# A change to a kernel

A Trainium2 kernel in Tile for eight cores. Each change is traced through the code before it is run; then its result is given, and at the end why.

## The reference

~~~python
import numpy as np
import jax
import jax.numpy as jnp
def _softmax(x, axis=-1):
    return jax.nn.softmax(x, axis=axis)
def _gelu(x):
    return jax.nn.gelu(x, approximate=True)
def _silu(x):
    return jax.nn.silu(x)
def _sigmoid(x):
    return jax.nn.sigmoid(x)
def _layernorm(x, axis=-1, eps=1e-5):
    m = jnp.mean(x, axis=axis, keepdims=True)
    v = jnp.var(x, axis=axis, keepdims=True)
    return (x - m) / jnp.sqrt(v + eps)
def _scatter_add(tgt, idx, src, axis=0):
    return tgt.at[idx].add(src)
def _segment_sum(src, seg, n):
    return jax.ops.segment_sum(src, seg, n)
kernel_name = 'mk_adj_preln_d2_adj_128_f04f2d'
def setup_float32(seed: int = 0):
    np.random.seed(seed)
    _w = jnp.asarray
    def _rec_inputs():
        import jax
        import jax.numpy as jnp
        _gk = jax.random.key(0)
        x = -0.000929 + 1 * jax.random.normal(jax.random.fold_in(_gk, 1), (8192, 128), jnp.float32)
        _w = (1.0 + jnp.arange(8192, dtype=jnp.float32)) ** -0.5
        _w = _w / _w.mean()
        _pij = jnp.clip(0.000976562 * _w[:, None] * _w[None, :], 0.0, 1.0)
        _a = jax.random.uniform(jax.random.fold_in(_gk, 2), (8192, 8192)) < _pij
        _a = jnp.logical_or(_a, jnp.eye(8192, dtype=bool))
        _af = _a.astype(jnp.float32)
        adj = _af
        return x, adj
    x, adj = _rec_inputs()
    def _L0_gnn_setup():
        import jax, jax.numpy as jnp
        import numpy as np
        N, DIN, DOUT = (8192, 128, 128)
        NEG = -9000000000000000.0
        ALPHA = 0.2
        key = jax.random.key(0)
        kx, ka, kw, ks, kr = jax.random.split(key, 5)
        X = jax.random.normal(kx, (N, DIN), dtype=jnp.float32)
        A = (jax.random.uniform(ka, (N, N)) < 0.01).astype(jnp.float32)
        A = A.at[jnp.arange(N), jnp.arange(N)].set(1.0)
        lim_w = float(np.sqrt(6.0 / (DIN + DOUT)))
        W = jax.random.uniform(kw, (DOUT, DIN), jnp.float32, -lim_w, lim_w)
        b = jnp.zeros((DOUT,), jnp.float32)
        lim_a = float(np.sqrt(6.0 / (DOUT + 1)))
        a_s = jax.random.uniform(ks, (DOUT, 1), jnp.float32, -lim_a, lim_a)
        a_r = jax.random.uniform(kr, (DOUT, 1), jnp.float32, -lim_a, lim_a)
        return {'X': X, 'A': A, 'W': W, 'b': b, 'a_s': a_s, 'a_r': a_r}
    _L0_gnn_all = _L0_gnn_setup()
    _L0_gnn_in = {k: v for k, v in _L0_gnn_all.items() if k in ('W', 'b', 'a_s', 'a_r', )}
    del _L0_gnn_all
    def _L1_gnn_setup():
        import jax, jax.numpy as jnp
        import numpy as np
        N = 8192
        F_IN = 128
        F_OUT = 128
        BLOCK = 64
        def _graph_pool(out, adj):
            neg = jnp.asarray(jnp.finfo(out.dtype).min, out.dtype)
            def body(_, adj_blk):
                masked = jnp.where(adj_blk[:, :, None] != 0, out[None, :, :], neg)
                return (None, jnp.max(masked, axis=1))
            _, blocks = jax.lax.scan(body, None, adj.reshape(N // BLOCK, BLOCK, N))
            return blocks.reshape(N, out.shape[-1])
        key = jax.random.key(0)
        k_in, k_adj, k_w, k_b = jax.random.split(key, 4)
        x = jax.random.normal(k_in, (N, F_IN), dtype=jnp.float32)
        adj = (jax.random.uniform(k_adj, (N, N)) < 0.01).astype(jnp.float32)
        adj = adj.at[jnp.arange(N), jnp.arange(N)].set(1.0)
        stdv = 1.0 / np.sqrt(F_OUT)
        weight = jax.random.uniform(k_w, (F_IN, F_OUT), minval=-stdv, maxval=stdv, dtype=jnp.float32)
        bias = jax.random.uniform(k_b, (F_OUT,), minval=-stdv, maxval=stdv, dtype=jnp.float32)
        return {'input': x, 'adj': adj, 'weight': weight, 'bias': bias}
    _L1_gnn_all = _L1_gnn_setup()
    _L1_gnn_in = {k: v for k, v in _L1_gnn_all.items() if k in ('weight', 'bias', )}
    del _L1_gnn_all
    return {
        "x": x,
        "adj": adj,
        "L0_gnn_W": _L0_gnn_in["W"],
        "L0_gnn_b": _L0_gnn_in["b"],
        "L0_gnn_a_s": _L0_gnn_in["a_s"],
        "L0_gnn_a_r": _L0_gnn_in["a_r"],
        "L1_gnn_weight": _L1_gnn_in["weight"],
        "L1_gnn_bias": _L1_gnn_in["bias"],
    }
def reference_float32(x, adj, L0_gnn_W, L0_gnn_b, L0_gnn_a_s, L0_gnn_a_r, L1_gnn_weight, L1_gnn_bias):
    import jax
    import jax.numpy as jnp
    def _L0_gnn_ref(X, A, W, b, a_s, a_r):
        import jax, jax.numpy as jnp
        import numpy as np
        N, DIN, DOUT = (8192, 128, 128)
        NEG = -9000000000000000.0
        ALPHA = 0.2
        H = X @ W.T + b
        s = H @ a_s
        r = H @ a_r
        e = jax.nn.leaky_relu(A * s + A * r.T, negative_slope=ALPHA)
        masked = jnp.where(A > 0, e, NEG)
        att = jax.nn.softmax(masked, axis=1)
        H_out = att @ H
        return H_out
    def _L1_gnn_ref(input, adj, weight, bias):
        import jax, jax.numpy as jnp
        import numpy as np
        N = 8192
        F_IN = 128
        F_OUT = 128
        BLOCK = 64
        def _graph_pool(out, adj):
            neg = jnp.asarray(jnp.finfo(out.dtype).min, out.dtype)
            def body(_, adj_blk):
                masked = jnp.where(adj_blk[:, :, None] != 0, out[None, :, :], neg)
                return (None, jnp.max(masked, axis=1))
            _, blocks = jax.lax.scan(body, None, adj.reshape(N // BLOCK, BLOCK, N))
            return blocks.reshape(N, out.shape[-1])
        h = input @ weight
        out = jnp.maximum(adj @ h + bias, 0.0)
        return _graph_pool(out, adj)
    h = jnp.maximum(_layernorm(x, axis=-1), 0.0)
    x = x + _L0_gnn_ref(h, adj, L0_gnn_W, L0_gnn_b, L0_gnn_a_s, L0_gnn_a_r)
    h = jnp.maximum(_layernorm(x, axis=-1), 0.0)
    x = x + _L1_gnn_ref(h, adj, L1_gnn_weight, L1_gnn_bias)
    return x
_drawn_inputs = setup_float32
def setup_float32(seed=0):
    import zlib
    import numpy as np
    out = dict(_drawn_inputs(seed))
    spreads = {'L0_gnn_b': (0.0, 0.1)}
    factors = {'L0_gnn_a_s': 36.547, 'L1_gnn_bias': 28.415}
    for name, (base, spread) in spreads.items():
        noise = np.random.default_rng([zlib.crc32(name.encode()), seed]).standard_normal(out[name].shape)
        drawn = base * np.exp(spread * noise) if base else spread * noise
        out[name] = jnp.asarray(drawn.astype(out[name].dtype))
    for name, factor in factors.items():
        out[name] = (out[name] * factor).astype(out[name].dtype)
    return out
def setup_inputs():
    return {k: jnp.asarray(v).astype(jnp.bfloat16) for k, v in setup_float32(0).items()}
def reference(**inputs):
    out = reference_float32(**{k: v.astype(jnp.float32) for k, v in inputs.items()})
    return jax.tree.map(lambda v: v.astype(jnp.bfloat16), out)
~~~

## The kernel

This version passes the check below. Parts that the changes do not touch are left out, as marked.

~~~python
from contextlib import ExitStack, nullcontext
import numpy as np
import concourse.bass as bass
from concourse import mybir
from concourse.kernels.custom_comms.mesh import tile_mesh_allgather_device
DT = mybir.dt
BF, F32, I32, U32 = DT.bfloat16, DT.float32, DT.int32, DT.uint32
ALU = mybir.AluOpType
AF = mybir.ActivationFunctionType
AX = mybir.AxisListType
PSUM = bass.MemoryType.PSUM
N, D, NC = 8192, 128, 8
HW = 132
GROUPS = [list(range(8))]
VT = [
# ... lines 16 to 32 left out
EARLY = (1, 2)
PIECES = {1: 0, 3: 2, 5: 4, 6: 6, 7: 7}
KP = 48
# ... lines 36 to 45 left out
def kernel(tc, ins, outs):
# ... lines 47 to 55 left out
    def gather_columns(dst, src):
        tile_mesh_allgather_device(tc, dst, src, "R (k a) t d -> S (a R) k t d", sizes={"k": 8, "a": 16},
                                   replica_groups=GROUPS)
    with ExitStack() as es:
        cst = es.enter_context(tc.tile_pool(name="cst", bufs=1))
        wk = es.enter_context(tc.tile_pool(name="wkX", bufs=1))
        psm = es.enter_context(tc.tile_pool(name="psm", bufs=1, space=PSUM))
        pab = es.enter_context(tc.tile_pool(name="pab", bufs=2, space=PSUM))
        pkw = es.enter_context(tc.tile_pool(name="pkw", bufs=2, space=PSUM))
        esb = es.enter_context(ExitStack())
        big = esb.enter_context(tc.tile_pool(name="big", bufs=1))
        at = [big.tile([128, 4, 64, 128], BF, name=f"at{h}") for h in range(2)]
        esA = esb.enter_context(ExitStack())
        pw = esA.enter_context(tc.tile_pool(name="wkA", bufs=1))
        W = pw.tile([128, D], BF, name="W")
        nc.sync.dma_start(W[:], ins["L0_gnn_W"][:, :])
        asr = pw.tile([128, 3], BF, name="asr")
        nc.sync.dma_start(asr[:, 0:1], ins["L0_gnn_a_s"][:, :])
        nc.sync.dma_start(asr[:, 1:2], ins["L0_gnn_a_r"][:, :])
        nc.sync.dma_start(asr[:, 2:3], ins["L0_gnn_b"][:].unsqueeze(1))
        xo = pw.tile([128, 8, D], BF, name="xo")
        nc.sync.dma_start(xo[:], x_c[bass.ds(pid, 1), :, :].rearrange("c (t p) d -> p (c t) d", p=128))
        W1 = cst.tile([128, D], BF, name="W1")
        nc.sync.dma_start(W1[:], ins["L1_gnn_weight"][:, :])
        bia = cst.tile([128, 1], BF, name="bia")
        nc.sync.dma_start(bia[:], ins["L1_gnn_bias"][:].unsqueeze(1))
        nat = at[1][:, 3, :, :].rearrange("p a b -> p (a b)")
        def transpose_rows(t):
            nc.sync.dma_start_transpose(
                at[t // 4][:, t % 4, :, :], adj_c[bass.ds(pid, 1), t * 128:(t + 1) * 128, :].rearrange("c a j -> (c a) j"))
        nc.sync.dma_start(nat, adj_c[bass.ds(pid, 1), 0:128, :].rearrange("c a j -> (c a) j"))
        for t in EARLY:
            transpose_rows(t)
        idf = pw.tile([128, 128], F32, name="idf")
        nc.vector.memset(idf[:], 1.0)
        nc.gpsimd.affine_select(idf[:], idf[:], pattern=[[-1, 128]], compare_op=ALU.is_equal, fill=0.0,
# ... lines 92 to 99 stand in the diff
        nc.vector.memset(half[:, 0:1], -0.5)
        nc.vector.memset(half[:, 1:2], 0.5)
        neg1 = cst.tile([128, 1], F32, name="neg1")
        nc.vector.memset(neg1[:], -1.0)
        pint = cst.tile([128, 1], I32, name="pint")
        nc.gpsimd.iota(pint[:], pattern=[[0, 1]], base=0, channel_multiplier=1)
        iri = pw.tile([128, 256], I32, name="iri", bufs=1)
# ... lines 107 to 112 stand in the diff
        nc.scalar.copy(Wx[:, 0:128], wtp[:])
        up = psm.tile([128, 2], F32, name="up", tag="sm")
        nc.tensor.matmul(up[:], lhsT=W[:], rhs=asr[:, 0:2], start=True, stop=True)
        us = cst.tile([128, 1], F32, name="us")
        nc.vector.tensor_copy(us[:], up[:, 0:1])
        ur = cst.tile([128, 1], F32, name="ur")
        nc.vector.tensor_copy(ur[:], up[:, 1:2])
        nc.vector.tensor_copy(Wx[:, 128:129], up[:, 1:2])
        bx = cst.tile([1, 129], BF, name="bx")
        bp = psm.tile([1, 128], F32, name="bp", tag="sm")
        nc.tensor.matmul(bp[:], lhsT=asr[:, 2:3], rhs=idb[:], start=True, stop=True)
        nc.vector.tensor_copy(bx[:, 0:128], bp[:])
        cr3 = cst.tile([128, 3], F32, name="cr3")
        asf = cst.tile([128, 3], F32, name="asf")
        nc.vector.tensor_copy(asf[:], asr[:])
        nc.vector.tensor_scalar(cr3[:, 0:2], asf[:, 0:2], asf[:, 2:3], None, ALU.mult)
# ... lines 129 to 135 left out
        nc.vector.tensor_scalar(c3[:, 3:4], c3[:, 2:3], 128.0 * 1.02, None, ALU.mult)
        nc.gpsimd.tensor_tensor(c3[:, 3:4], c3[:, 3:4], half[:, 1:2], ALU.pow)
        nR = cst.tile([128, 4], F32, name="nR")
        nc.vector.tensor_scalar(nR[:, 0:1], c3[:, 3:4], c3[:, 1:2], -1.0, ALU.add, ALU.mult)
        nc.vector.tensor_scalar(nR[:, 1:2], nR[:, 0:1], 0.2, None, ALU.mult)
        nc.vector.tensor_scalar(nR[:, 2:3], nR[:, 0:1], 0.8, None, ALU.mult)
# ... lines 142 to 150 left out
        for v, row in enumerate(VT):
            nc.gpsimd.memset(lim[:, 0, v:v + 1], 128.0 * row[6])
            nc.gpsimd.memset(lim[:, 1, v:v + 1], 128.0 * row[7])
        badi = cst.tile([128, 1], I32, name="badi")
        def layernorm(pool, src, dst, nt):
# ... lines 156 to 162 left out
            nc.vector.tensor_scalar(rs[:], mv[:, :, 1], 1e-5, None, ALU.add)
            nc.gpsimd.tensor_tensor(rs[:], rs[:], half[:, 0:1].to_broadcast([128, nt]), ALU.pow)
            for t in range(nt):
                nc.vector.tensor_scalar(dst[:, t, :], src[:, t, :], mv[:, t, 0:1], rs[:, t:t + 1],
                                        ALU.subtract, ALU.mult)
        x2 = cst.tile([128, 8, D], F32, name="x2")
        nc.scalar.copy(x2[:], xo[:])
        hs = pw.tile([128, 8, HW], BF, name="hs")
        nc.vector.memset(hs[:, :, 128:132], 0.0)
        qr = pw.tile([128, 8, 2], F32, name="qr")
        e_own = cst.tile([128, 8], BF, name="e_own")
        e_bc = cst.tile([128, 128], BF, name="e_bc")
        for g in range(0, 8, 4):
            ho = pw.tile([128, 4, D], F32, name="ho", tag="ho", bufs=2)
            layernorm(pw, xo[:, g:g + 4, :], ho, 4)
            hp_ = pab.tile([128, 4, 128], F32, name="hp_", tag="b")
            for t in range(4):
                nc.tensor.transpose(hp_[:, t, :], ho[:, t, :], idf[:])
            hoB = pw.tile([128, 4, 128], BF, name="hoB", tag="hoB", bufs=2)
            nc.scalar.activation(hoB[:], hp_[:], AF.Relu)
            hoT = pw.tile([128, 4, 128], F32, name="hoT", tag="hoT", bufs=2)
            nc.vector.tensor_scalar(hoT[:], hp_[:], 0.0, None, ALU.max)
            for i in range(0, 4, 2):
                hp = pab.tile([128, 2, 129], F32, name="hp", tag="a")
                for j in range(2):
                    nc.tensor.matmul(hp[:, j, :], lhsT=hoB[:, i + j, :], rhs=Wx[:], start=True, stop=False)
                    nc.tensor.matmul(hp[:, j, :], lhsT=onesb[0:1, :], rhs=bx[:], start=False, stop=True)
                t = g + i
                nc.scalar.activation(qr[:, t:t + 2, 0:1], hp[:, :, 128:129], AF.Exp, bias=nR[:, 1:2], scale=0.2)
                nc.scalar.activation(hs[:, t:t + 2, 129:130], hp[:, :, 128:129], AF.Exp, bias=nR[:, 2:3], scale=0.8)
                for j in range(2):
                    nc.vector.tensor_scalar(hs[:, t + j, 0:128], hp[:, j, 0:128], qr[:, t + j, 0:1], None, ALU.mult)
                nc.vector.tensor_copy(hs[:, t:t + 2, 128:129], qr[:, t:t + 2, 0:1])
            if g == 0:
                sp = psm.tile([128, 128], F32, name="sp", tag="sm")
                nc.tensor.matmul(sp[:], lhsT=us[:].to_broadcast([128, 128]), rhs=hoT[:, 0, :], start=True, stop=True)
                zz = pw.tile([128, 128], F32, name="zz", tag="zz")
                nc.vector.tensor_scalar(zz[:], sp[:], nR[:, 3:4], 60.0, ALU.add, ALU.min)
                nc.scalar.activation(e_bc[:], zz[:], AF.Exp, scale=0.8)
            spo = psm.tile([128, 4], F32, name="spo", tag="sm")
            for t in range(4):
                nc.tensor.matmul(spo[:, t:t + 1], lhsT=hoT[:, t, :], rhs=us[:], start=True, stop=True)
# ... lines 205 to 281 stand in the diff
        esA.close()
        esA = esb.enter_context(ExitStack())
        wl = esA.enter_context(tc.tile_pool(name="wkL", bufs=1))
        rho = wl.tile([128, 8, 8], F32, name="rho")
        nc.scalar.copy(rho[:], Hs[:, :, :, 129])
        h2o = wl.tile([128, 8, D], BF, name="h2o", tag="ho")
        wb = wk.tile([128, 1024], BF, name="wb")
        def add_pos(ps, us, S):
            k, n = 16 // S, len(range(64)[us])
            nc.tensor.matmul(ps, lhsT=onesb[0:1, :], rhs=phi[:, us, :].to_broadcast([1, n, k]), start=True, stop=False)
            nc.tensor.matmul(ps, lhsT=onesb[0:1, :], rhs=plo[:, :, ::S].to_broadcast([1, n, k]), start=False, stop=False)
        def pack(t, h, pos):
            kw = pkw.tile([128, 512], F32, name="kw", tag="kw")
            if pos:
                add_pos(kw[:], slice(h, 64, 2), 1)
            for u in range(32):
                nc.tensor.matmul(kw[:, u * 16:u * 16 + 16], lhsT=at[t // 4][:, t % 4, 2 * u + h, :], rhs=pk[:],
                                 start=not pos, stop=(not pos) or u == 31)
            return kw
# ... lines 301 to 308 left out
        def slots(v, kws):
            t, r0, n, S, Wk, K, lo, hi = VT[v]
            F = 1024 // S
            Wn = Wk or F
            ki = wk.tile([128, Wn, 1], I32, name="ki", tag="ki", bufs=2)
            if Wk:
                ws = wk.tile([128, Wk], F32, name="ws", tag="ws", bufs=2)
                n = Wk // len(kws)
                for h, kw in enumerate(kws):
                    wrk = wk.tile([128, F // len(kws)], F32, name="mr", tag="mrw", bufs=2)
                    top8s(kw(), F // len(kws), n, ws[:, h * n:(h + 1) * n], wrk[:])
# ... lines 320 to 323 left out
            bits = wk.tile([128, Wn, 8], I32, name="bits", tag="bits", bufs=1)
            nc.vector.tensor_tensor(bits[:], ki[:].to_broadcast([128, Wn, 8]), maskc[:].to_broadcast([128, Wn, 8]),
                                    ALU.bitwise_and)
            kp = wk.tile([128, Wn, 1], I32, name="kp", tag="kp", bufs=2)
            nc.vector.tensor_scalar(kp[:], ki[:], 8191, None, ALU.bitwise_and)
            kf = wk.tile([128, Wn, 1], F32, name="kf", tag="kf", bufs=2)
            if S == 1:
                nc.vector.tensor_copy(kf[:], kp[:])
            else:
                nc.vector.tensor_scalar(kf[:], kp[:], hub[v][1][:, 0:1], None, ALU.add)
            tv = wk.tile([128, Wn, 8], F32, name="tv", tag="tv", bufs=1)
            nc.vector.tensor_tensor(tv[:], kf[:].to_broadcast([128, Wn, 8]), tb[:].to_broadcast([128, Wn, 8]), ALU.add)
            kk = wk.tile([128, Wn, 8], F32, name="kk", tag="kk", bufs=2)
            nc.vector.scalar_tensor_tensor(kk[:], bits[:], 1.0, tv[:], ALU.min, ALU.mult)
            vs = wk.tile([128, K], F32, name="vs", tag="vs", bufs=2)
            top8s(kk[:].rearrange("p w b -> p (w b)"), Wn * 8, K, vs[:], None)
            nc.vector.tensor_copy(ovf[:, 5 * v + 2:5 * v + 3], vs[:, K - 1:K])
            return vs
        hub = {}
# ... lines 343 to 359 stand in the diff
            nb = hi - lo
            cnt = wk.tile([128, 1], F32, name="cnt", tag="cnt", bufs=2)
            valid = wk.tile([128, K], F32, name="valid", tag="valid", bufs=2)
            nc.vector.tensor_scalar(valid[:], vs[:], 0.0, 0.0, ALU.is_gt, ALU.add, accum_out=cnt[:])
            cb = wk.tile([128, 1], BF, name="cb", tag="cb", bufs=2)
# ... lines 365 to 372 stand in the diff
            else:
                nc.vector.tensor_scalar(off, op[:], offs[:, v - 1, 3:4], None, ALU.add)
            ti = wk.tile([128, 3, K], I32, name="ti", tag="ti", bufs=2)
            nc.vector.tensor_scalar(ti[:, 0, :], vs[:], -1.0, 0.0, ALU.add, ALU.max)
            nc.vector.tensor_scalar(ti[:, 1, :], ti[:, 0, :], 31, None, ALU.bitwise_and)
            nc.vector.tensor_scalar(ti[:, 2, :], ti[:, 0, :], 5, None, ALU.logical_shift_right)
            Vc = wk.tile([128, 4, K], BF, name="Vc", tag="Vc", bufs=2)
            nc.vector.tensor_copy(Vc[:, 0, :], ti[:, 2, :])
            fl = wk.tile([128, K], F32, name="fl", tag="fl", bufs=2)
            f2 = wk.tile([128, K], F32, name="f2", tag="f2", bufs=2)
            if S == 1:
                nc.vector.tensor_tensor(fl[:], ti[:, 1, :], firstc[:, 0:K], ALU.add)
                nc.vector.tensor_scalar(f2[:], iof1[:, 0:K], cnt[:], None, ALU.is_equal)
            else:
                d = wk.tile([128, 2], F32, name="d", tag="d", bufs=2)
                nc.vector.tensor_scalar(d[:], off[:, 1:3], off[:, 0:1], None, ALU.subtract)
                nc.vector.tensor_scalar(fl[:], iof[:, 0:K], d[:, 0:1], 32.0, ALU.is_equal, ALU.mult)
                nc.vector.tensor_add(fl[:], fl[:], ti[:, 1, :])
                nc.vector.tensor_scalar(f2[:], iof1[:, 0:K], d[:, 1:2], None, ALU.is_equal)
            nc.vector.scalar_tensor_tensor(Vc[:, 1, :], f2[:], 64.0, fl[:], ALU.mult, ALU.add)
            nc.vector.tensor_copy(Vc[:, 2, :], (prow if S == 1 else hub[v][2])[:].to_broadcast([128, K]))
# ... lines 394 to 397 left out
            pi = wk.tile([128, 2, K], I32, name="pi", tag="pi", bufs=2)
            nc.vector.tensor_scalar(pi[:, 0, :], iof[:, 0:K], off[:, 0:1], None, ALU.add)
            nc.vector.tensor_scalar(pi[:, 1, :], pi[:, 0, :], 7, None, ALU.logical_shift_right)
            bk = wk.tile([128, K, 1], BF, name="bk", tag="bk", bufs=2)
            nc.vector.scalar_tensor_tensor(bk[:, :, 0], pi[:, 1, :], float(1 - lo), valid[:], ALU.add, ALU.mult)
            om = wk.tile([128, 1], I32, name="om", tag="om", bufs=2)
            nc.vector.tensor_scalar(om[:], pi[:, 0, 0:1], 127, None, ALU.bitwise_and)
            omf = wk.tile([128, 1], F32, name="omf", tag="omf", bufs=2)
            nc.vector.tensor_copy(omf[:], om[:])
            Z = wk.tile([128, KP + 128], BF, name="Z", tag="Z", bufs=2)
            nc.vector.tensor_scalar(Z[:], zi[:], omf[:], None, ALU.is_equal)
            bo = wk.tile([128, 1, nb, K], BF, name="bo", tag="bo")
            nc.vector.tensor_tensor(bo[:, 0], bk[:].rearrange("p k o -> p o k").to_broadcast([128, nb, K]),
                                    iob1[:, :, 0:nb].rearrange("p o b -> p b o").to_broadcast([128, nb, K]), ALU.is_equal)
            rh = wk.tile([128, nv, nb, K], BF, name="rh", tag="rh")
            spread = nc.vector.tensor_tensor(rh[:], bo[:].to_broadcast([128, nv, nb, K]),
                                    Vc[:, 0:nv, :].unsqueeze(2).to_broadcast([128, nv, nb, K]), ALU.mult)
            if first:
                nc.tensor.matmul(E[:], lhsT=zb[:, 0:128], rhs=zb[:, 0:nv * NB[t]], start=True, stop=False)
            with behind(QUEUE.get((t, "edges"))):
                for k in range(K):
                    placed = nc.tensor.matmul(E[:, :, lo:hi], lhsT=Z[:, KP - k:KP - k + 128], rhs=rh[:, :, :, k],
# ... lines 420 to 434 left out
        def unpack(g):
            a = co[g[0]]
            n = sum(NB[t] for t in g)
            lo = wk.tile([128, 3, n], I32, name="lo", tag="lo", bufs=1)
            nc.vector.tensor_copy(lo[:, 0, :], EE[:, 1, a:a + n])
            nc.vector.tensor_scalar(lo[:, 1, :], lo[:, 0, :], 31, None, ALU.bitwise_and)
            nc.vector.scalar_tensor_tensor(idxa[:, a:a + n], EE[:, 0, a:a + n], 32.0, lo[:, 1, :], ALU.mult, ALU.add)
            nc.vector.tensor_scalar(lo[:, 2, :], lo[:, 0, :], 32, None, ALU.bitwise_and)
            nc.vector.tensor_scalar(nsta[:, a:a + n], lo[:, 2, :], 0.0, None, ALU.is_equal)
            nc.vector.tensor_scalar(lsta[:, a:a + n], lo[:, 0, :], 64.0, None, ALU.is_ge)
        acc = {}
        packed = {}
# ... lines 447 to 450 left out
        def extract(v, between=None):
            t, r0, n, S, Wk, K, lo, hi = VT[v]
            F = 1024 // S
            if S == 1:
                kws = packed.pop(t) if t in packed else [lambda h=h: pack(t, h, True)[:] for h in range(2)]
            else:
                if v == 0:
                    for h in range(2):
                        nc.scalar.copy(wb[:].rearrange("p (u h l) -> p h u l", h=2, l=16)[:, h],
                                       pack(0, h, False)[:].rearrange("p (u l) -> p u l", l=16))
                make_hub(v)
                def hubwords():
                    kw = pkw.tile([128, 512], F32, name="kwh", tag="kw")
                    add_pos(kw[:, 0:F], slice(0, 64), S)
                    wv = wb[:].rearrange("p (w s) -> p s w", s=S)
                    for s in range(S):
                        nc.tensor.matmul(kw[:, 0:F], lhsT=hub[v][0][:, S - s:S - s + 128], rhs=wv[:, s, :],
                                         start=False, stop=s == S - 1)
                    return kw[:, 0:F]
# ... lines 470 to 475 left out
            if S == 1 and t < 7:
                with behind(QUEUE.get((t + 1, "words"))):
                    ahead = [pack(t + 1, h, True)[:] for h in range(2)]
                packed[t + 1] = [lambda kw=kw: kw for kw in ahead]
# ... lines 480 to 488 left out
        def layer1(part, h2s, halves):
            for m, t in enumerate(PARTS[part]):
                for k in range(8):
                    for i in halves:
                        nc.tensor.matmul(o1p[i][:], lhsT=h2s[:, k, m, :], rhs=at[i][:, :, 8 * t + k, :],
                                         start=t == 0 and k == 0, stop=t == 7 and k == 7)
        def layer0_dense():
            num = pab.tile([128, 129], F32, name="num", tag="b")
            for j0 in range(0, 64, 4):
# ... lines 498 to 502 left out
                nc.gpsimd.tensor_tensor(wt[:], T[:], at[0][:, 0, j0:j0 + 4, :], ALU.mult)
                for jt in range(j0, j0 + 4):
                    Hj = Hs[:, jt % 8, jt // 8, 0:129]
                    nc.tensor.matmul(num[:], lhsT=at[0][:, 0, jt, :], rhs=Hj, start=jt == 0, stop=False)
# ... lines 507 to 510 left out
        def residual(t, num):
# ... lines 512 to 514 left out
            nc.scalar.copy(sums[part][:, t - part[0], :], num[:])
        def layer0_sparse(t):
            nb = NB[t]
            num = pab.tile([128, 129], F32, name="nums", tag="a")
            for b0 in range(0, nb, 4):
                g = min(4, nb - b0)
                G = wl.tile([128, 4, HW], BF, name="G", tag="G", bufs=6)
                for b in range(b0, b0 + g):
                    Gb = G[:, b - b0, :]
                    oh = wl.tile([128, 128], BF, name="oh", tag="oh", bufs=14)
                    nc.vector.tensor_scalar(oh[:], iorow[:], rid[t][:, b:b + 1], None, ALU.is_equal)
                    nc.gpsimd.indirect_dma_start(
                        out=Gb, out_offset=None, in_=htab[:, :],
                        in_offset=bass.IndirectOffsetOnAxis(ap=idx[t][:, b:b + 1], axis=0))
# ... lines 529 to 536 left out
        def finish0(part, h2s):
# ... lines 538 to 540 left out
            for t in range(n):
                nc.vector.scalar_tensor_tensor(x2[:, a + t, :], sums[PARTS[part]][:, t, 0:128], rd[:, t, :], x2[:, a + t, :],
                                               ALU.mult, ALU.add)
            hb = wl.tile([128, n, D], BF, name="hb", tag="o1o")
            layernorm(wl, x2[:, a:a + n, :], hb, n)
            for c in range(0, n, 4):
                g = min(4, n - c)
                hop = pab.tile([128, 4, 128], BF, name="hop2", tag="a")
                for t in range(g):
                    nc.tensor.transpose(hop[:, t, :], hb[:, c + t, :], idb[:])
                hT = wl.tile([128, 4, 128], BF, name="hT", tag="hT")
                nc.scalar.activation(hT[:, 0:g, :], hop[:, 0:g, :], AF.Relu)
                h2p = pab.tile([128, 4, 128], F32, name="h2p", tag="a")
                for t in range(g):
                    nc.tensor.matmul(h2p[:, t, :], lhsT=hT[:, t, :], rhs=W1[:], start=True, stop=True)
                nc.scalar.copy(h2o[:, a + c:a + c + g, :], h2p[:, 0:g, :])
            gather_columns(h2s, h2o[:, a:a + n, :])
        def general(ws):
            idg = ws.tile([128, 128], F32, name="idg")
            nc.vector.tensor_copy(idg[:], idb[:])
# ... lines 561 to 567 left out
            for t in range(8):
                ho = ws.tile([128, 1, D], F32, name="ho", tag="ho")
                layernorm(ws, xs[:, t:t + 1, :], ho, 1)
                hop = pab.tile([128, 128], F32, name="hop", tag="a")
# ... lines 572 to 576 left out
                hp = pab.tile([128, 128], F32, name="hp", tag="a")
                nc.tensor.matmul(hp[:], lhsT=hoB[:], rhs=Wx[:, 0:128], start=True, stop=False)
                nc.tensor.matmul(hp[:], lhsT=onesb[0:1, :], rhs=bx[:, 0:128], start=False, stop=True)
                nc.scalar.copy(hg[:, t, 0:128], hp[:])
                sp = pab.tile([128, 128], F32, name="sp", tag="b")
                nc.tensor.matmul(sp[:], lhsT=us[:].to_broadcast([128, 128]), rhs=hoT[:], start=True, stop=True)
                nc.vector.tensor_scalar(s_bc[:, t, :], sp[:], c3[:, 0:1], None, ALU.add)
                so = pab.tile([128, 2], F32, name="so", tag="b")
                nc.tensor.matmul(so[:, 0:1], lhsT=hoT[:], rhs=us[:], start=True, stop=True)
                nc.tensor.matmul(so[:, 1:2], lhsT=hoT[:], rhs=ur[:], start=True, stop=True)
                nc.vector.tensor_scalar(s_own[:, t:t + 1], so[:, 0:1], c3[:, 0:1], None, ALU.add)
                r1 = ws.tile([128, 1], F32, name="r1", tag="r1")
                nc.vector.tensor_scalar(r1[:], so[:, 1:2], c3[:, 1:2], None, ALU.add)
# ... lines 590 to 594 left out
            nc.vector.tensor_tensor(ra[:], Hg[:, :, :, 128], Hg[:, :, :, 129], ALU.add)
            nc.vector.memset(Hg[:, :, :, 128:129], 1.0)
            csp = psm.tile([128, 129], F32, name="csp", tag="sm")
            for jt in range(64):
                nc.tensor.matmul(csp[:], lhsT=onesb[:], rhs=Hg[:, jt % 8, jt // 8, 0:129], start=jt == 0, stop=jt == 63)
# ... lines 600 to 603 left out
            for t in range(8):
                mx = ws.tile([128, 128], F32, name="mx", tag="mx")
                nc.vector.memset(mx[:], -3e30)
                def masked(jt):
                    a = ws.tile([128, 128], F32, name="a", tag="a", bufs=2)
                    nc.vector.tensor_scalar(a[:], at[t // 4][:, t % 4, jt, :], -1.0, 1e30, ALU.add, ALU.mult)
                    return a
                for jt in range(64):
                    a = masked(jt)
                    nc.vector.scalar_tensor_tensor(mx[:], a[:], ra[:, jt % 8, jt // 8:jt // 8 + 1], mx[:], ALU.add, ALU.max)
                mT = pab.tile([128, 128], F32, name="mT", tag="a")
                nc.tensor.transpose(mT[:], mx[:], idg[:])
                mr = ws.tile([128, 3], F32, name="mr_", tag="mr_")
                nc.vector.reduce_max(mr[:, 0:1], mT[:], axis=AX.X)
                nc.vector.tensor_scalar(em[:, t:t + 1], mr[:, 0:1], -1e29, None, ALU.is_lt)
                nc.vector.tensor_scalar(mr[:, 0:1], mr[:, 0:1], s_own[:, t:t + 1], None, ALU.add)
                nc.vector.tensor_scalar(mr[:, 1:2], mr[:, 0:1], 0.2, None, ALU.mult)
# ... lines 621 to 623 left out
                mbp = pab.tile([128, 128], F32, name="mbp", tag="a")
                nc.tensor.transpose(mbp[:], mb[:], idg[:])
                nc.vector.tensor_copy(mb[:], mbp[:])
                num = pab.tile([128, 129], F32, name="numg", tag="b")
                for jt in range(64):
                    a = masked(jt)
                    z = ws.tile([128, 128], F32, name="z", tag="z", bufs=2)
                    nc.vector.tensor_scalar(z[:], s_bc[:, t, :], ra[:, jt % 8, jt // 8:jt // 8 + 1], None, ALU.add)
                    nc.vector.scalar_tensor_tensor(z[:], z[:], 0.2, z[:], ALU.mult, ALU.max)
                    nc.vector.tensor_sub(z[:], z[:], mb[:])
                    nc.vector.tensor_tensor(z[:], z[:], a[:], ALU.add)
# ... lines 635 to 637 left out
                    nc.vector.tensor_tensor(p[:], z[:], at[t // 4][:, t % 4, jt, :], ALU.mult)
                    nc.tensor.matmul(num[:], lhsT=p[:], rhs=Hg[:, jt % 8, jt // 8, 0:129], start=jt == 0, stop=jt == 63)
                nm = ws.tile([128, 129], F32, name="nm", tag="nm")
                nc.vector.scalar_tensor_tensor(nm[:], cs[:], em[:, t:t + 1], num[:], ALU.mult, ALU.add)
                nc.vector.reciprocal(nm[:, 128:129], nm[:, 128:129])
                nc.vector.scalar_tensor_tensor(x2[:, t, :], nm[:, 0:128], nm[:, 128:129], x2[:, t, :], ALU.mult, ALU.add)
                ho = ws.tile([128, 1, D], F32, name="ho", tag="ho")
                layernorm(ws, x2[:, t:t + 1, :], ho, 1)
                hop = pab.tile([128, 128], F32, name="hop", tag="a")
# ... lines 647 to 649 left out
                hp = pab.tile([128, 128], F32, name="hp", tag="a")
                nc.tensor.matmul(hp[:], lhsT=hoB[:], rhs=W1[:], start=True, stop=True)
                nc.scalar.copy(hd[:, t, :], hp[:])
            h2 = big.tile([128, 8, 8, D], BF, name="h2g", tag="hs")
            gather_columns(h2[:], hd[:])
            og = [pab.tile([128, 4, 128], F32, name=f"og{i}", tag="b") for i in range(2)]
            for jt in range(64):
                for i in range(2):
                    nc.tensor.matmul(og[i][:], lhsT=h2[:, jt % 8, jt // 8, :], rhs=at[i][:, :, jt, :],
                                     start=jt == 0, stop=jt == 63)
            for i in range(2):
                oT = ws.tile([128, 4, 128], BF, name="oT", tag="oT")
                nc.scalar.activation(oT[:], og[i][:], AF.Relu, bias=bia_f[:])
                for t in range(4):
                    tp = pab.tile([128, 128], BF, name="tpg", tag="a")
                    nc.tensor.transpose(tp[:], oT[:, t, :], idb[:])
                    nc.vector.tensor_copy(hd[:, 4 * i + t, :], tp[:])
# ... lines 667 to 669 left out
            for t in range(8):
                cols = ws.tile([128, 128], BF, name="cols", tag="cols")
                with tc.For_i(0, 128) as i:
                    m2 = ws.tile([128, 4, D], BF, name="m2", tag="m2")
                    for q in range(4):
                        mk = ws.tile([128, 16, 1], BF, name="mk", tag="mk")
                        nc.vector.tensor_copy(mk[:], at[t // 4][:, t % 4, 16 * q:16 * q + 16, bass.ds(i, 1)])
                        pr = ws.tile([128, 2, 8, D], BF, name="pr", tag="pr")
                        nc.vector.tensor_tensor(pr[:], o1[:, :, 2 * q:2 * q + 2, :].rearrange("p k t d -> p t k d"),
                                                mk[:].rearrange("p (t k) o -> p t k o", k=8).to_broadcast([128, 2, 8, D]), ALU.mult)
                        nc.vector.tensor_reduce(m2[:, q, :], pr[:].rearrange("p t k d -> p d t k"), axis=AX.XY, op=ALU.max)
                    nc.vector.tensor_tensor(m2[:, 0:2, :], m2[:, 0:2, :], m2[:, 2:4, :], ALU.max)
                    nc.vector.tensor_tensor(m2[:, 0, :], m2[:, 0, :], m2[:, 1, :], ALU.max)
                    tp = pab.tile([128, 128], BF, name="tpg", tag="a")
                    nc.tensor.transpose(tp[:], m2[:, 0, :], idb[:])
                    nc.vector.reduce_max(cols[:, bass.ds(i, 1)], tp[:], axis=AX.X)
                tp = pab.tile([128, 128], BF, name="tpg", tag="a")
                nc.tensor.transpose(tp[:], cols[:], idb[:])
                mo = ws.tile([128, 128], F32, name="mo", tag="mo")
                nc.vector.tensor_scalar(em[:, t:t + 1], em[:, t:t + 1], float(np.finfo(np.float32).min), None, ALU.mult)
                nc.vector.tensor_scalar(mo[:], tp[:], em[:, t:t + 1], None, ALU.add)
                nc.vector.tensor_add(fg[:, t, :], mo[:], x2[:, t, :])
            eg = big.tile([128, 8, 8, D], BF, name="eg", tag="hs")
            tile_mesh_allgather_device(tc, eg[:], fg[:], "R p t d -> S p R t d", replica_groups=GROUPS)
            for t in range(8):
# ... lines 695 to 700 stand in the diff
        o1p = [pab.tile([128, 4, 128], F32, name=f"o1p{i}", tag="b") for i in range(2)]
        for _ in dense:
            pass
        steps = {"sparse": layer0_sparse, "finish": lambda part: finish0(part, h2s[part])}
        for t in range(1, 8):
            def between():
                for step, n in SLOTS[t]:
                    steps[step](n)
            extract(t + 4, between if t in SLOTS else None)
        layer0_sparse(7)
        finish0(len(PARTS) - 1, h2s[-1])
        for part in range(len(PARTS) - 1):
            layer1(part, h2s[part], (0, 1))
        o1T = wl.tile([128, 8, 128], BF, name="o1T", tag="ho")
        o1o = wl.tile([128, 8, 128], BF, name="o1o", tag="o1o")
        for i in range(2):
            layer1(len(PARTS) - 1, h2s[-1], (i,))
            nc.scalar.activation(o1T[:, 4 * i:4 * i + 4, :], o1p[i][:], AF.Relu, bias=bia_f[:])
            tpo = pab.tile([128, 4, 128], BF, name="tpo", tag="a")
            for t in range(4):
                nc.tensor.transpose(tpo[:, t, :], o1T[:, 4 * i + t, :], idb[:])
# ... lines 722 to 727 left out
        fc = wk.tile([128, 6, 5 * len(VT) + 1], F32, name="fc", tag="kk", bufs=2)
        nc.vector.tensor_tensor(fc[:, 0, :], ovf[:], thr[:], ALU.is_gt)
        nc.vector.reduce_sum(bad[:, 0:1], fc[:, 0, :], axis=AX.X)
        nv_ = len(VT)
        nc.vector.tensor_tensor(fc[:, 1, 0:nv_], offs[:, :, 2], offs[:, :, 1], ALU.is_le)
        nc.vector.tensor_tensor(fc[:, 2, 0:nv_], offs[:, :, 3], lim[:, 1, :], ALU.is_gt)
        nc.vector.tensor_tensor(fc[:, 3, 0:nv_], offs[:, :, 0], lim[:, 0, :], ALU.is_lt)
        nc.vector.reduce_sum(bad[:, 1:4], fc[:, 1:4, 0:nv_], axis=AX.X)
# ... lines 736 to 738 left out
        nc.tensor.matmul(badp[:], lhsT=onesb[:], rhs=badb[:], start=True, stop=True)
        esC = esb.enter_context(ExitStack())
        wc = esC.enter_context(tc.tile_pool(name="wkC", bufs=2))
        finf = wc.tile([128, 8 * D + 2], BF, name="finf", bufs=1)
        fin = finf[:, 2:].rearrange("p (t d) -> p t d", d=D)
        nc.vector.reduce_max(bad[:, 4:5], badp[:], axis=AX.X)
# ... lines 745 to 747 left out
        for n_, t in enumerate(order):
            nb = NB[t]
            pool = pab.tile([128, 128], F32, name="pool", tag="b")
            prev = None
            for b0 in range(0, nb, 4):
# ... lines 753 to 755 left out
                gT = pab.tile([128, 4, 128], BF, name="gT", tag="a")
                ns = psm.tile([128, 4, 128], F32, name="ns", tag="sm")
                for b in range(g):
                    nc.tensor.matmul(ns[:, b, :], lhsT=nst[t][:, b0 + b:b0 + b + 1].to_broadcast([128, 128]), rhs=idb[:],
                                     start=True, stop=True)
                nss = wc.tile([128, 4, 128], BF, name="nss", tag="nss", bufs=2)
                nc.scalar.copy(nss[:, 0:g, :], ns[:, 0:g, :])
                for b in range(g):
                    nc.gpsimd.indirect_dma_start(
                        out=G[:, b, :], out_offset=None, in_=o1tab[:, :],
                        in_offset=bass.IndirectOffsetOnAxis(ap=idx[t][:, b0 + b:b0 + b + 1], axis=0))
                    nc.tensor.transpose(gT[:, b, :], G[:, b, :], idb[:])
                sc = wc.tile([128, 4, 128], BF, name="scn", tag="scn")
                nc.vector.tensor_tensor_scan(
                    sc[:, 0:g, :].rearrange("p b e -> p (b e)"), nss[:, 0:g, :].rearrange("p b e -> p (b e)"),
                    gT[:, 0:g, :].rearrange("p b e -> p (b e)"), 0.0 if prev is None else prev, ALU.mult, ALU.max)
                prev = sc[:, g - 1, 127:128]
                if blk % 2:
                    bT = psm.tile([128, 4, 128], BF, name="bT", tag="E")
                else:
                    bT = pkw.tile([128, 4, 128], BF, name="bT", tag="kw")
                sb = wc.tile([128, 4, 128], BF, name="sb", tag="sb")
                for b in range(g):
                    nc.tensor.transpose(bT[:, b, :], sc[:, b, :], idb[:])
                for b in range(g):
                    nc.scalar.activation(sb[:, b, :], bT[:, b, :], AF.Copy, scale=lst[t][:, b0 + b:b0 + b + 1])
                for b in range(g):
                    oe = wc.tile([128, 128], BF, name="oe", tag="oe", bufs=6)
                    nc.vector.tensor_scalar(oe[:], iorow[:], rid[t][:, b0 + b:b0 + b + 1], None, ALU.is_equal)
                    nc.tensor.matmul(pool[:], lhsT=oe[:], rhs=sb[:, b, :], start=b0 + b == 0, stop=b0 + b == nb - 1)
            nc.vector.tensor_add(fin[:, n_, :], x2[:, t, :], pool[:])
            if n_ in PIECES:
# ... lines 788 to 790 left out
                tile_mesh_allgather_device(tc, evf[:], finf[:, a * D + 2 - f0:(n_ + 1) * D + 2], "R p f -> S p R f",
# ... lines 792 to 797 left out
                if a == 0:
                    nc.vector.tensor_reduce(bad[:, 5:6], evf[:, :, 0], axis=AX.X, op=ALU.max)
                    nc.vector.tensor_scalar(badi[:], bad[:, 5:6], 0.5, None, ALU.is_gt)
        esC.close()
        flag = nc.values_load(badi[0:1, 0:1], min_val=0, max_val=1)
        with tc.If(flag > 0):
            with tc.tile_pool(name="wkS", bufs=1) as ws:
                general(ws)
~~~

## The check

Each version is built for the chip and then run in the instruction-level simulator with its race detector on. The run must end, and the outputs must be finite and agree with the reference within bounds. A version can fail by a data race, a semaphore race, a deadlock, NaN or inf, wrong values, a read of memory that it has not written, or a refusal by the build. The simulator fills memory that was never written with NaN and refuses most reads of bytes that still belong to an earlier tile. Tile gives a tile its slot at its first write; tiles of one tag take their slots in the order in which the code first writes them, while other ready work may be reordered; a deadlock over slots is found when the kernel is built.

## Change 1, to the kernel above

~~~diff
--- before.py
+++ after.py
@@ -92,8 +92,9 @@
                                 base=0, channel_multiplier=1)
         idb = cst.tile([128, 128], BF, name="idb")
         nc.vector.tensor_copy(idb[:], idf[:])
-        onesb = cst.tile([128, 128], BF, name="onesb")
-        nc.vector.memset(onesb[:], 1.0)
+        ones2 = cst.tile([128, 144], BF, name="ones2")
+        nc.vector.memset(ones2[:], 1.0)
+        onesb = ones2[:, 0:128]
         onesf = pw.tile([128, 128], F32, name="onesf")
         nc.vector.memset(onesf[:], 1.0)
         half = cst.tile([128, 2], F32, name="half")
@@ -107,6 +108,58 @@
         nc.gpsimd.iota(iri[:], pattern=[[1, 256]], base=0, channel_multiplier=0)
         ziw = pw.tile([128, KP + 128], I32, name="ziw", bufs=1)
         nc.gpsimd.iota(ziw[:], pattern=[[1, KP + 128]], base=128 - KP, channel_multiplier=0)
+        iorow = cst.tile([128, 128], BF, name="iorow")
+        nc.vector.tensor_copy(iorow[:], iri[:, 0:128])
+        iof = cst.tile([128, KP], F32, name="iof")
+        nc.vector.tensor_copy(iof[:], iri[:, 0:KP])
+        iof1 = cst.tile([128, KP], F32, name="iof1")
+        nc.vector.tensor_scalar(iof1[:], iof[:], 1.0, None, ALU.add)
+        firstc = cst.tile([128, KP], I32, name="firstc")
+        nc.vector.tensor_scalar(firstc[:], iof[:], 0.0, 32.0, ALU.is_equal, ALU.mult)
+        prow = cst.tile([128, 1], BF, name="prow")
+        nc.vector.tensor_copy(prow[:], pint[:])
+        iob1 = cst.tile([128, 1, 32], BF, name="iob1")
+        nc.vector.tensor_scalar(iob1[:, 0, :], iri[:, 0:32], 1.0, None, ALU.add)
+        zi = cst.tile([128, KP + 128], BF, name="zi")
+        nc.vector.tensor_scalar(ziw[:], ziw[:], 127, None, ALU.bitwise_and)
+        nc.vector.tensor_copy(zi[:], ziw[:])
+        pm = pw.tile([128, 2], I32, name="pm", bufs=1)
+        nc.vector.tensor_scalar(pm[:, 0:1], pint[:], 7, None, ALU.bitwise_and)
+        nc.vector.tensor_scalar(pm[:, 1:2], pint[:], 3, None, ALU.logical_shift_right)
+        pmf = pw.tile([128, 2], F32, name="pmf", bufs=1)
+        nc.vector.tensor_copy(pmf[:], pm[:])
+        e8 = pw.tile([128, 8], F32, name="e8", bufs=1)
+        nc.vector.tensor_copy(e8[:], iri[:, 0:8])
+        tb = cst.tile([128, 1, 8], F32, name="tb")
+        nc.vector.tensor_scalar(tb[:, 0, :], e8[:], 64.0, 1.0, ALU.mult, ALU.add)
+        p2 = pw.tile([128, 8], F32, name="p2", bufs=1)
+        for b in range(8):
+            nc.gpsimd.memset(p2[:, b:b + 1], float(1 << (13 + b)))
+        maskc = cst.tile([128, 1, 8], I32, name="maskc")
+        nc.vector.tensor_copy(maskc[:, 0, :], p2[:])
+        sel8 = pw.tile([128, 8], F32, name="sel8", bufs=1)
+        val = pw.tile([128, 1], F32, name="val", bufs=1)
+        nc.vector.tensor_scalar(sel8[:], e8[:], pmf[:, 0:1], None, ALU.is_equal)
+        nc.vector.tensor_mul(sel8[:], sel8[:], p2[:])
+        nc.vector.reduce_sum(val[:], sel8[:], axis=AX.X)
+        pk = cst.tile([128, 16], BF, name="pk")
+        nc.vector.tensor_scalar(pk[:], iri[:, 0:16], pmf[:, 1:2], val[:], ALU.is_equal, ALU.mult)
+        plo = cst.tile([1, 1, 16], BF, name="plo")
+        nc.vector.tensor_scalar(plo[:, 0, :], iri[0:1, 0:16], 512.0, None, ALU.mult)
+        wi = pw.tile([1, 2, 64], I32, name="wi")
+        nc.vector.tensor_scalar(wi[:, 0, :], iri[0:1, 0:64], 3, None, ALU.logical_shift_right)
+        nc.vector.tensor_scalar(wi[:, 1, :], iri[0:1, 0:64], 7, None, ALU.bitwise_and)
+        phi = cst.tile([1, 64, 1], BF, name="phi")
+        nc.vector.scalar_tensor_tensor(phi[:, :, 0], wi[:, 1, :], 8.0, wi[:, 0, :], ALU.mult, ALU.add)
+        zb = cst.tile([128, 128], BF, name="zb")
+        nc.vector.memset(zb[:], 0.0)
+        tri = {}
+        for S in (1, 2, 4, 8, 16):
+            for nm, base in (("lt", 0), ("le", S)):
+                m = cst.tile([128, 128 // S, S], BF, name=f"tri{nm}{S}")
+                nc.gpsimd.affine_select(m[:], ones2[:, 0:128].rearrange("p (a b) -> p a b", b=S), pattern=[[S, 128 // S], [0, S]],
+                                        compare_op=ALU.is_gt, fill=0.0, base=base, channel_multiplier=-1)
+                tri[nm, S] = m[:].rearrange("p a b -> p (a b)")
         wtp = psm.tile([128, 128], BF, name="wtp", tag="sm")
         nc.tensor.transpose(wtp[:], W[:], idb[:])
         Wx = cst.tile([128, 129], BF, name="Wx")
@@ -205,77 +258,10 @@
             zo = pw.tile([128, 4], F32, name="zo", tag="zo")
             nc.vector.tensor_scalar(zo[:], spo[:], nR[:, 3:4], 60.0, ALU.add, ALU.min)
             nc.scalar.activation(e_own[:, g:g + 4], zo[:], AF.Exp, scale=0.8)
-        iorow = cst.tile([128, 128], BF, name="iorow")
-        nc.vector.tensor_copy(iorow[:], iri[:, 0:128])
-        iof = cst.tile([128, KP], F32, name="iof")
-        nc.vector.tensor_copy(iof[:], iri[:, 0:KP])
-        iof1 = cst.tile([128, KP], F32, name="iof1")
-        nc.vector.tensor_scalar(iof1[:], iof[:], 1.0, None, ALU.add)
-        firstc = cst.tile([128, KP], I32, name="firstc")
-        nc.vector.tensor_scalar(firstc[:], iof[:], 0.0, 32.0, ALU.is_equal, ALU.mult)
-        prow = cst.tile([128, 1], BF, name="prow")
-        nc.vector.tensor_copy(prow[:], pint[:])
-        iob1 = cst.tile([128, 1, 32], BF, name="iob1")
-        nc.vector.tensor_scalar(iob1[:, 0, :], iri[:, 0:32], 1.0, None, ALU.add)
-        zi = cst.tile([128, KP + 128], BF, name="zi")
-        nc.vector.tensor_scalar(ziw[:], ziw[:], 127, None, ALU.bitwise_and)
-        nc.vector.tensor_copy(zi[:], ziw[:])
-        pm = pw.tile([128, 2], I32, name="pm", bufs=1)
-        nc.vector.tensor_scalar(pm[:, 0:1], pint[:], 7, None, ALU.bitwise_and)
-        nc.vector.tensor_scalar(pm[:, 1:2], pint[:], 3, None, ALU.logical_shift_right)
-        pmf = pw.tile([128, 2], F32, name="pmf", bufs=1)
-        nc.vector.tensor_copy(pmf[:], pm[:])
-        e8 = pw.tile([128, 8], F32, name="e8", bufs=1)
-        nc.vector.tensor_copy(e8[:], iri[:, 0:8])
-        tb = cst.tile([128, 1, 8], F32, name="tb")
-        nc.vector.tensor_scalar(tb[:, 0, :], e8[:], 64.0, 1.0, ALU.mult, ALU.add)
-        p2 = pw.tile([128, 8], F32, name="p2", bufs=1)
-        for b in range(8):
-            nc.gpsimd.memset(p2[:, b:b + 1], float(1 << (13 + b)))
-        maskc = cst.tile([128, 1, 8], I32, name="maskc")
-        nc.vector.tensor_copy(maskc[:, 0, :], p2[:])
-        sel8 = pw.tile([128, 8], F32, name="sel8", bufs=1)
-        val = pw.tile([128, 1], F32, name="val", bufs=1)
-        nc.vector.tensor_scalar(sel8[:], e8[:], pmf[:, 0:1], None, ALU.is_equal)
-        nc.vector.tensor_mul(sel8[:], sel8[:], p2[:])
-        nc.vector.reduce_sum(val[:], sel8[:], axis=AX.X)
-        pk = cst.tile([128, 16], BF, name="pk")
-        nc.vector.tensor_scalar(pk[:], iri[:, 0:16], pmf[:, 1:2], val[:], ALU.is_equal, ALU.mult)
-        plo = cst.tile([1, 1, 16], BF, name="plo")
-        nc.vector.tensor_scalar(plo[:, 0, :], iri[0:1, 0:16], 512.0, None, ALU.mult)
-        wi = pw.tile([1, 2, 64], I32, name="wi")
-        nc.vector.tensor_scalar(wi[:, 0, :], iri[0:1, 0:64], 3, None, ALU.logical_shift_right)
-        nc.vector.tensor_scalar(wi[:, 1, :], iri[0:1, 0:64], 7, None, ALU.bitwise_and)
-        phi = cst.tile([1, 64, 1], BF, name="phi")
-        nc.vector.scalar_tensor_tensor(phi[:, :, 0], wi[:, 1, :], 8.0, wi[:, 0, :], ALU.mult, ALU.add)
-        ioq = cst.tile([128, 144], BF, name="ioq")
-        nc.vector.tensor_copy(ioq[:], iri[:, 0:144])
-        zb = cst.tile([128, 128], BF, name="zb")
-        nc.vector.memset(zb[:], 0.0)
-        tri = {}
-        for S in (1, 2, 4, 8, 16):
-            sh = S.bit_length() - 1
-            us_ = pw.tile([128, 1], I32, name="us_", tag="us_")
-            nc.vector.tensor_scalar(us_[:], pint[:], sh, None, ALU.logical_shift_right)
-            uf = pw.tile([128, 1], F32, name="uf", tag="uf")
-            nc.vector.tensor_copy(uf[:], us_[:])
-            vsi = pw.tile([128, 128], I32, name="vsi", tag="vsi")
-            nc.vector.tensor_scalar(vsi[:], iri[:, 0:128], sh, None, ALU.logical_shift_right)
-            vf = pw.tile([128, 128], BF, name="vf", tag="vf")
-            nc.vector.tensor_copy(vf[:], vsi[:])
-            for nm, op in (("lt", ALU.is_gt), ("le", ALU.is_ge)):
-                m = cst.tile([128, 128], BF, name=f"tri{nm}{S}")
-                nc.vector.tensor_scalar(m[:], vf[:], uf[:], None, op)
-                tri[nm, S] = m
         Hs = big.tile([128, 8, 8, HW], BF, name="Hs", tag="hs")
         gather_columns(Hs[:], hs[:])
         transpose_rows(3)
         nc.sync.dma_start(columns(htab), Hs[:])
-        for q in range(8):
-            tp = pab.tile([128, 8, 128], BF, name="tp", tag="b")
-            for j in range(8):
-                nc.tensor.transpose(tp[:, j, :], nat[:, (q * 8 + j) * 128:(q * 8 + j + 1) * 128], idb[:])
-            nc.scalar.copy(at[0][:, 0, q * 8:q * 8 + 8, :], tp[:])
         for t in range(1, 8):
             if t not in EARLY and t != 3:
                 transpose_rows(t)
@@ -343,17 +329,17 @@
         offs = cst.tile([128, len(VT), 4], F32, name="offs")
         def make_hub(v):
             t, r0, n, S, Wk, K, lo, hi = VT[v]
-            ci = wk.tile([128, 3], I32, name="ci", tag="ci", bufs=2)
+            ci = wk.tile([128, 2], I32, name="ci", tag="ci", bufs=2)
             nc.vector.tensor_scalar(ci[:, 0:1], pint[:], S - 1, None, ALU.bitwise_and)
             nc.vector.tensor_scalar(ci[:, 1:2], pint[:], S.bit_length() - 1, None, ALU.logical_shift_right)
-            nc.vector.tensor_scalar(ci[:, 2:3], pint[:], 1 - r0, S, ALU.add, ALU.mult)
-            sc = wk.tile([128, 3], F32, name="sc", tag="sc", bufs=2)
+            sc = wk.tile([128, 2], F32, name="sc", tag="sc", bufs=2)
             nc.vector.tensor_copy(sc[:], ci[:])
             nc.vector.tensor_scalar(sc[:, 0:1], sc[:, 0:1], 512.0, None, ALU.mult)
             rb = wk.tile([128, 1], BF, name="rb", tag="rb", bufs=2)
             nc.vector.tensor_scalar(rb[:], sc[:, 1:2], float(r0), None, ALU.add)
             m = wk.tile([128, 144], BF, name="mat", tag="mat", bufs=2)
-            nc.vector.tensor_scalar(m[:], ioq[:], sc[:, 2:3], None, ALU.is_equal)
+            nc.gpsimd.affine_select(m[:], ones2[:], pattern=[[1, 144]], compare_op=ALU.is_equal, fill=0.0,
+                                    base=-(1 - r0) * S, channel_multiplier=-S)
             hub[v] = (m, sc, rb)
         def compact(v, vs, E, first, last):
             t, r0, n, S, Wk, K, lo, hi = VT[v]
@@ -365,8 +351,8 @@
             nc.vector.tensor_copy(cb[:], cnt[:])
             op = psm.tile([128, 4], F32, name="op", tag="sm")
             with behind(QUEUE.get((t, "counts"))):
-                for j, w_ in enumerate((tri["lt", 1], tri["lt", S], tri["le", S], onesb)):
-                    nc.tensor.matmul(op[:, j:j + 1], lhsT=w_[:], rhs=cb[:], start=True, stop=True)
+                for j, w_ in enumerate((tri["lt", 1], tri["lt", S], tri["le", S], onesb[:])):
+                    nc.tensor.matmul(op[:, j:j + 1], lhsT=w_, rhs=cb[:], start=True, stop=True)
             off = offs[:, v, :]
             if first:
                 nc.vector.tensor_copy(off, op[:])
@@ -695,6 +681,12 @@
                 nc.sync.dma_start(out[t * 1024:(t + 1) * 1024, :].rearrange("(p c) d -> p c d", c=8), eg[:, :, t, :])
         bia_f = cst.tile([128, 1], F32, name="bia_f")
         nc.scalar.copy(bia_f[:], bia[:])
+        packed[1] = [lambda kw=pack(1, h, True)[:]: kw for h in range(2)]
+        for q in range(8):
+            tp = pab.tile([128, 8, 128], BF, name="tp", tag="b")
+            for j in range(8):
+                nc.tensor.transpose(tp[:, j, :], nat[:, (q * 8 + j) * 128:(q * 8 + j + 1) * 128], idb[:])
+            nc.scalar.copy(at[0][:, 0, q * 8:q * 8 + 8, :], tp[:])
         dense = layer0_dense()
         hflat = big.tile([128, 64 * D], BF, name="h2s", tag="hs")
         h2s = [hflat[:, 8 * p[0] * D:8 * (p[-1] + 1) * D].rearrange("p (k t d) -> p k t d", k=8, d=D) for p in PARTS]
~~~

### Trace

**Step 1. The hunks in order.**
1. `onesb` becomes a slice of a new `ones2` [128,144] BF tile.
2. The constants (`iorow` to `zb`) move up. `tri` is now built by `affine_select`, and `ioq` is gone.
3. The old constants block is removed, and so are the eight `nat` transpose groups (pab tag "b", `at[0][:,0]`).
4. `make_hub` has `ci` and `sc` at two columns; `m` comes from `affine_select`.
5. `compact` passes `tri` entries as access patterns.
6. Just before `dense`, `packed[1]` is filled by two `pack` calls (pkw tag "kw", bufs=2), and the `nat` groups follow.

**Step 2. `ones2`.** The memset covers all 144 columns before the `tri` and `make_hub` reads. `onesb[0:1, :]` and `onesb[:]` slice an access pattern, as `nat[:, ...]` and `xo[:, g:g + 4, :]` do. The matmuls get 128 contiguous BF columns. Closed by `onesb = ones2[:, 0:128]`.

**Step 3. Moved constants.** They read `pint`, `iri` and `ziw`, whose iotas stand just above, and `half` is not among them. `e8`, `p2`, `pm` and `pmf` are each written before use, in `pw`, which lives until `esA.close()`. No reader precedes the new place. Closed.

**Step 4. `tri` values.** Old "lt": (q>>sh) > (p>>sh). New: S*a - p > 0 with a = q//S. For S=4, p=5: a ≥ 2, and the old form gives a > 1, the same. For p=4, a=1 gives 0, not kept; old 1 > 1 is false. "le" adds base S: for p=5, 4a + 4 - 5 > 0 gives a ≥ 1; old a ≥ 1. For S=1, "le" is q + 1 - p > 0, so q ≥ p. The `idf` line shows the same convention: the input stays where the comparison holds, and the fill goes elsewhere. GpSimd touches only SBUF here. Values agree.

**Step 5. Hub matrix.** Old: q = (p + 1 - r0)*S. New: q - S*p - (1 - r0)*S = 0, the same. With r0=0, S=16, p=0 the one stands at q=16, inside 144. `hub[v][1]` is read in printed lines only at column 0; lines 394 to 397 are not printed. No fault visible.

**Step 6. Who writes `nat` before the moved transposes?** `nat = at[1][:, 3, :, :]`, loaded with rows 0 to 127. The loop that stays in place is `for t in range(1, 8): if t not in EARLY and t != 3: transpose_rows(t)`, for t = 4, 5, 6, 7. For t=7, `at[t // 4][:, t % 4, :, :]` is `at[1][:, 3]`: the very bytes of `nat`. Before, the eight groups of transposes read `nat` ahead of that loop, so the DMA for t=7 was ordered after them. Now the program writes tile 7 first, and the transposes q=0..7 read it afterwards. Tile orders a read after the earlier write, so there is no race, but the content is wrong: `at[0][:, 0, jt, :]` becomes rows of tile 7 instead of the transposed rows of tile 0. No other printed line writes `at[0][:, 0]`, since `transpose_rows` never runs with t=0. Layer 0 dense, the hub packing, `layer1` and `general` all read it. Even the fallback cannot repair this, because it reads the same `at`. Wrong results are certain if the kernel runs.

**Step 7. Slots of tag "kw".** `packed[1]` calls `pack(1, 0, True)` and `pack(1, 1, True)`, each first writing a `pkw.tile(... tag="kw")`. With bufs=2 both slots are now taken. Their readers are in `slots` for the first S=1 entry of t=1. The loop after `for _ in dense: pass` calls `extract(t + 4)`, so t=1 is v=5. Entries v=0..4 belong to tile 0. Their calls are in left-out lines, but their results are needed before, and no printed line after the loop covers them.

**Step 8. What do entries 0 to 4 need?** `extract(0)` runs `pack(0, h, False)` for h=0, 1 and then `hubwords`, each with a new tile of tag "kw". The third tile, `pack(0, 0, False)`, can be written only after a `packed[1]` tile is released, so after the v=5 readers. Can those run early, as other ready work may?

**Step 9. Does v=5 depend on the hubs?** For S=1, F=1024. If `Wk` were 0, `bits`, `tv` and two `kk` would take 4*1024*32 = 131072 bytes per partition beside 131072 for `at`, above the usable 208 KiB that the Trainium skill's SBUF page gives. So v=5 has `Wk`, and its first readers are `top8s(kw(), ...)` writing `ws` (tag "ws", bufs=2) and `mr` (tag "mrw", bufs=2). Tiles of one tag are first written in code order. If any hub entry has `Wk`, its `ws` must be first written before that of v=5.

**Step 10. Does a hub entry have `Wk`?** VT is left out. The `tri` loop carries S=2, where F=512. Without `Wk`, the four tiles take 4*512*32 = 65536 bytes; with `at` 131072 and `Hs` 8*8*132*2 = 16896 this is 213504, above about 208 KiB (about 212,800). So an S=2 entry must have `Wk`. The division by `len(kws)` in the `Wk` branch also fits a hub with one word tile. That S=2 is in use is inferred from `for S in (1, 2, 4, 8, 16)`, not from a printed row.

**Step 11. The cycle.** The first hub `kw` tile waits for a release of `packed[1]`. That release waits for v=5's `top8s`. That waits for its `ws` turn behind the hub's `ws`. The hub's `ws` is written from `hubwords`, whose `kw` tile stands behind `pack(0, ...)`. In the previous code no `kw` tile of t=1 existed until v=5 was reached, so the hubs had both slots. The cycle is over slots, found when the kernel is built.

**Step 12. Remaining places.** The moved `tp` tiles (tag "b", bufs=2) come before `num` and `o1p` of the same tag. Each is released by its `nc.scalar.copy`, so that tag does not block. `packed` is defined before the new line, and `kw=pack(...)` binds at definition. PE and ScalarE operands are as before.

**Step 13. Weighing.** Two faults stand: the slot cycle over "kw", met when the build orders the tiles, and the stale `nat`, certain in the values if a run happens. The cycle rests on one hub entry with `Wk`, which the space sum supports. Were there none, the result would be wrong values, perhaps with inf from rows left without neighbours. Deadlock is met first.

Verdict before the run: it deadlocks (chance of passing: 2 in 100).

### Result

The version produced NaN or inf.

~~~text
concourse.bass_interp.WorkerFailure: Worker process crashed during simulation: 1 (exit code 1), 4 (exit code 1), 5 (exit code 1), 6 (exit code 1), 7 (exit code 1)
Worker 1 raised bass_rust.NonfiniteError: rd_1789 has 1 nonfinite elements, 0.78125%
(The other workers' errors are in this exception's `raised`, and on stderr.)
~~~

## Trying a fix

Step 6 found this fault: `nat` is overwritten by `transpose_rows(7)`. `rd_1789`'s one nonfinite element, 0.78125% or 1 of 128, on worker 1 is likely tile 0's reciprocal of an empty sum, the inf of step 13. Tile 7's DMA must follow the moved reads.

~~~diff
--- before.py
+++ after.py
@@ -264,5 +264,5 @@
         nc.sync.dma_start(columns(htab), Hs[:])
         for t in range(1, 8):
-            if t not in EARLY and t != 3:
+            if t not in EARLY and t not in (3, 7):
                 transpose_rows(t)
         esA.close()
@@ -688,4 +688,5 @@
                 nc.tensor.transpose(tp[:, j, :], nat[:, (q * 8 + j) * 128:(q * 8 + j + 1) * 128], idb[:])
             nc.scalar.copy(at[0][:, 0, q * 8:q * 8 + 8, :], tp[:])
+        transpose_rows(7)
         dense = layer0_dense()
         hflat = big.tile([128, 64 * D], BF, name="h2s", tag="hs")
~~~

The eight groups now read rows 0 to 127 from `nat`, and the DMA for t=7 is traced after them, so it waits for those reads. Tiles 4 to 6 stay early, and no space is added. The build already passed with `packed[1]` holding two "kw" slots, which speaks against the deadlock. What remains is the later place of one transposing DMA and a values fault in an unprinted reader of the hub columns, both unlikely. Chance of passing: 86 in 100.

The patched version passed the check.

The pass confirms that tile 7's DMA, placed after the moved transposes, removes the failure; the patched version was not run on a chip. It cures the fault and keeps the change, giving up only the early issue of that one transposing DMA. Tiles 4 to 6 need no move. That `rd` is tile 0's reciprocal is a guess at left-out lines, which the pass does not prove.

## Why change 1 failed

The rule is Tile's program-order dependencies plus the aliasing of `nat`. Before the change the eight groups stood ahead of the loop.

Tile 7 arrives already transposed and is transposed again, so each sum in `layer0_dense` runs over tile 7's rows in one column residue, where self-loops guarantee nothing for most residues.

On a chip the same ordered overwrite would give wrong adjacency, so harm is real; the fallback `general` reads the same `at`.

The trace in hindsight. Step 6 found the cause, but step 13 ranked it behind a deadlock that does not exist. The cycle that steps 7 to 11 build is false: the failing version itself was built and simulated until the nonfinite value was found. The conclusions of steps 11 and 13 fail; which link of steps 7 to 10 breaks, the printed lines do not tell. The patched version also keeps `packed[1] = [lambda kw=pack(1, h, True)[:]: kw for h in range(2)]` and builds, so no cycle over tag "kw" stands there, and the repair does not touch that tag.

Step 7 assumed that entries 0 to 4 are extracted after the two `pack` calls and before v=5, because "their results are needed before". No printed line shows that call; the printed calls are `extract(t + 4, ...)` only. A cycle resting on an unprinted call should have stayed a question.

Step 6 needed to be followed to its number. On core c, `"(p c) d -> p c d"` gives row i of tile 7 the global number 7168+8i+c, so self-loops reach only 16 of 128 column residues. The other 112 expect about 4.2 edges each, so nearly 2 empty sums per core are to be expected. Step 13 named an inf only as an aside, from "rows left without neighbours"; the likely empty sums are over columns, since each row of tile 7 keeps its self-loop.

To carry over. When a block that reads an aliased buffer is moved later, check every write to those bytes that stays behind, and follow the wrong contents to the first division. Rank a fault certain from printed lines above one that needs an unprinted call.
